# Attention phase: row maxima transposed once and split into high and low parts from PSUM, causal mask products cut into 64-row halves, and the small constant buffers reshaped to match

A Trainium2 kernel in raw Bass, reviewed for correctness before it was run.

## The reference

~~~python
import numpy as np
import jax
import jax.numpy as jnp
def _softmax(x, axis=-1):
    return jax.nn.softmax(x, axis=axis)
def _gelu(x):
    return jax.nn.gelu(x, approximate=True)
def _silu(x):
    return jax.nn.silu(x)
def _sigmoid(x):
    return jax.nn.sigmoid(x)
def _layernorm(x, axis=-1, eps=1e-05):
    m = jnp.mean(x, axis=axis, keepdims=True)
    v = jnp.var(x, axis=axis, keepdims=True)
    return (x - m) / jnp.sqrt(v + eps)
def _scatter_add(tgt, idx, src, axis=0):
    return tgt.at[idx].add(src)
def _segment_sum(src, seg, n):
    return jax.ops.segment_sum(src, seg, n)
kernel_name = 'mk_seq_postln_d1_jaxref_r8_c61703'
def setup_inputs(seed: int=0):
    np.random.seed(seed)
    _w = jnp.asarray
    def _L0_attn_setup():
        import jax, jax.numpy as jnp
        import numpy as np
        D_MODEL = 256
        N_HEADS = 16
        HEAD_DIM = D_MODEL // N_HEADS
        ROPE_THETA = 10000.0
        BATCH = 2
        SEQ_LEN = 256
        def _apply_rope(x):
            S = x.shape[2]
            inv_freq = 1.0 / ROPE_THETA ** (jnp.arange(0, HEAD_DIM, 2, dtype=jnp.float32) / HEAD_DIM)
            t = jnp.arange(S, dtype=jnp.float32)
            freqs = jnp.outer(t, inv_freq)
            cos = jnp.cos(freqs)
            sin = jnp.sin(freqs)
            x1 = x[..., 0::2]
            x2 = x[..., 1::2]
            rot = jnp.stack([x1 * cos - x2 * sin, x1 * sin + x2 * cos], axis=-1)
            return rot.reshape(x.shape)
        key = jax.random.key(seed)
        ks = jax.random.split(key, 5)
        scale = 1.0 / np.sqrt(D_MODEL)
        x = jax.random.normal(ks[0], (BATCH, SEQ_LEN, D_MODEL), dtype=jnp.float32)
        Wq = jax.random.normal(ks[1], (D_MODEL, D_MODEL), dtype=jnp.float32) * scale
        Wk = jax.random.normal(ks[2], (D_MODEL, D_MODEL), dtype=jnp.float32) * scale
        Wv = jax.random.normal(ks[3], (D_MODEL, D_MODEL), dtype=jnp.float32) * scale
        Wo = jax.random.normal(ks[4], (D_MODEL, D_MODEL), dtype=jnp.float32) * scale
        return {'x': x, 'Wq': Wq, 'Wk': Wk, 'Wv': Wv, 'Wo': Wo}
    _L0_attn_in = _L0_attn_setup()
    def _L0_ffn_setup():
        import jax, jax.numpy as jnp
        import numpy as np
        def _sparsify_2to4(h):
            B, S, I = h.shape
            g = h.reshape(B, S, I // 4, 4)
            a = jnp.abs(g)
            _, idx = jax.lax.top_k(a, 2)
            pos = jnp.arange(4)
            mask = (pos == idx[..., 0:1]) | (pos == idx[..., 1:2])
            return (g * mask.astype(g.dtype)).reshape(B, S, I)
        key = jax.random.key(seed)
        k1, k2, k3, k4 = jax.random.split(key, 4)
        B, S, H, I = (4, 256, 256, 1024)
        x = jax.random.normal(k1, (B, S, H), dtype=jnp.float32)
        w_gate = jax.random.normal(k2, (H, I), dtype=jnp.float32) / np.sqrt(H)
        w_up = jax.random.normal(k3, (H, I), dtype=jnp.float32) / np.sqrt(H)
        w_down = jax.random.normal(k4, (I, H), dtype=jnp.float32) / np.sqrt(I)
        return {'x': x, 'w_gate': w_gate, 'w_up': w_up, 'w_down': w_down}
    _L0_ffn_in = _L0_ffn_setup()
    _d = {'L0_attn_x': _L0_attn_in['x'], 'L0_attn_Wq': _L0_attn_in['Wq'], 'L0_attn_Wk': _L0_attn_in['Wk'], 'L0_attn_Wv': _L0_attn_in['Wv'], 'L0_attn_Wo': _L0_attn_in['Wo'], 'L0_ffn_w_gate': _L0_ffn_in['w_gate'], 'L0_ffn_w_up': _L0_ffn_in['w_up'], 'L0_ffn_w_down': _L0_ffn_in['w_down']}
    _x0 = _d['L0_attn_x']
    _d['L0_attn_x'] = jax.random.normal(jax.random.fold_in(jax.random.key(seed), 1), (8, 512, 256), dtype=_x0.dtype)
    del _x0
    return _d
def reference(L0_attn_x, L0_attn_Wq, L0_attn_Wk, L0_attn_Wv, L0_attn_Wo, L0_ffn_w_gate, L0_ffn_w_up, L0_ffn_w_down):
    def _L0_attn_ref(x, Wq, Wk, Wv, Wo):
        import jax, jax.numpy as jnp
        import numpy as np
        D_MODEL = 256
        N_HEADS = 16
        HEAD_DIM = D_MODEL // N_HEADS
        ROPE_THETA = 10000.0
        BATCH = 2
        SEQ_LEN = 256
        def _apply_rope(x):
            S = x.shape[2]
            inv_freq = 1.0 / ROPE_THETA ** (jnp.arange(0, HEAD_DIM, 2, dtype=jnp.float32) / HEAD_DIM)
            t = jnp.arange(S, dtype=jnp.float32)
            freqs = jnp.outer(t, inv_freq)
            cos = jnp.cos(freqs)
            sin = jnp.sin(freqs)
            x1 = x[..., 0::2]
            x2 = x[..., 1::2]
            rot = jnp.stack([x1 * cos - x2 * sin, x1 * sin + x2 * cos], axis=-1)
            return rot.reshape(x.shape)
        B, S, _ = x.shape
        q = (x @ Wq.T).reshape(B, S, N_HEADS, HEAD_DIM).transpose(0, 2, 1, 3)
        k = (x @ Wk.T).reshape(B, S, N_HEADS, HEAD_DIM).transpose(0, 2, 1, 3)
        v = (x @ Wv.T).reshape(B, S, N_HEADS, HEAD_DIM).transpose(0, 2, 1, 3)
        q = _apply_rope(q)
        k = _apply_rope(k)
        scores = jnp.einsum('bhqd,bhkd->bhqk', q, k) / np.sqrt(HEAD_DIM).astype(np.float32)
        causal = jnp.tril(jnp.ones((S, S), dtype=bool))
        scores = jnp.where(causal, scores, -jnp.inf)
        attn = jax.nn.softmax(scores, axis=-1)
        out = jnp.einsum('bhqk,bhkd->bhqd', attn, v)
        out = out.transpose(0, 2, 1, 3).reshape(B, S, N_HEADS * HEAD_DIM)
        return out @ Wo.T
    def _L0_ffn_ref(x, w_gate, w_up, w_down):
        import jax, jax.numpy as jnp
        import numpy as np
        def _sparsify_2to4(h):
            B, S, I = h.shape
            g = h.reshape(B, S, I // 4, 4)
            a = jnp.abs(g)
            _, idx = jax.lax.top_k(a, 2)
            pos = jnp.arange(4)
            mask = (pos == idx[..., 0:1]) | (pos == idx[..., 1:2])
            return (g * mask.astype(g.dtype)).reshape(B, S, I)
        h = jax.nn.silu(jnp.einsum('bsh,hi->bsi', x, w_gate)) * jnp.einsum('bsh,hi->bsi', x, w_up)
        h_sparse = _sparsify_2to4(h)
        return jnp.einsum('bsi,ih->bsh', h_sparse, w_down)
    x = L0_attn_x
    x = _layernorm(x + _L0_attn_ref(x, L0_attn_Wq, L0_attn_Wk, L0_attn_Wv, L0_attn_Wo), axis=-1)
    x = _layernorm(x + _L0_ffn_ref(x, L0_ffn_w_gate, L0_ffn_w_up, L0_ffn_w_down), axis=-1)
    return x
_drawn_inputs = setup_inputs
def setup_inputs(seed=0):
    import zlib
    import numpy as np
    out = dict(_drawn_inputs(seed))
    spreads = {}
    factors = {}
    for name, (base, spread) in spreads.items():
        noise = np.random.default_rng([zlib.crc32(name.encode()), seed]).standard_normal(out[name].shape)
        drawn = base * np.exp(spread * noise) if base else spread * noise
        out[name] = jnp.asarray(drawn.astype(out[name].dtype))
    for name, factor in factors.items():
        out[name] = (out[name] * factor).astype(out[name].dtype)
    return out
~~~

## The kernel before

This version passed the check below.

Parts that the change does not touch are left out, as marked.

~~~python
from contextlib import ExitStack
import concourse.bass as bass
from concourse import mybir
f32 = mybir.dt.float32
f32r = mybir.dt.float32r
bf16 = mybir.dt.bfloat16
ALU = mybir.AluOpType
ACT = mybir.ActivationFunctionType
AX = mybir.AxisListType
P = 128
B, S, D = 8, 512, 256
H, DH = 16, 16
I = 1024
NT = S // P
NC = D // P
HH = H // 2
EPS = 1e-5
NEG = -1e30
G4 = 4
NG = H // G4
ROWS = 64
ROWS_MAX = 3 * DH
ROWS_EXP = 3 * DH + 2
SLOTS = 20
STEPS = 20
FILLS = 20
Q3, Q02, Q1 = range(3)
FILL_KIND = [(0, Q3), (0, Q02), (1, Q3), (1, Q02), (0, Q1)]
FILL_AT = -25
WTILE = [0, 2, 1, 3]
WIN = 3
FIRST = {Q3: 9, Q02: 2, Q1: 6}
MISC = [
# ... lines 34 to 37 left out
BANK = {(op, i): n % 3 for n, (op, i, _) in enumerate(MISC)}
T_PART = [0, 2, 1, 3]
V_FIRST, V_LAST = 0, 3
PV_FIRST_AT, PV_REST_AT = 3, 6
ROPE_AT = [-49, -49, -48, -47, -47, -46, -45, -45, -44, -44, -43, -43]
SPLIT_AT = [-54, -53]
QUARTER_AT = [-32, -30, -25, -20]
# ... lines 45 to 49 left out
LN_AT = [47, 48]
G_FROM, G_TO = -50, SLOTS * (B - 1) + 51
WARM_FROM, WARM, WARM_END = SLOTS * (B - 1), 2, 24
def slot_of(op, b, i):
# ... lines 54 to 60 left out
    return SLOTS * b + at
def batch_at(g, at):
    b, r = divmod(g - at, SLOTS)
    return b if r == 0 and 0 <= b < B else None
def batches_of(g, op, i, later=0):
    return [b for b in range(B) if slot_of(op, b, i) + later == g]
def misc_at(g):
# ... lines 68 to 76 left out
USES = bank_uses()
# ... lines 78 to 81 left out
class Shared:
    def __init__(self, nc, ctx):
        def sb(name, shape, dt=f32):
            return ctx.enter_context(nc.sbuf_tensor(name, shape, dt))
        def stack(pair):
            flat = pair[:].rearrange("p l c k q -> p (l c k q)")
            return flat.rearrange("p (hh n) -> p hh n", n=S)
# ... lines 89 to 94 left out
        self.x1_out = ctx.enter_context(nc.semaphore("x1_out"))
# ... lines 96 to 98 left out
        self.weights_in = ctx.enter_context(nc.semaphore("ffn_weights_in"))
        self.xr_in = ctx.enter_context(nc.semaphore("xr_in"))
        self.w_parts = ctx.enter_context(nc.semaphore("w_parts"))
# ... lines 102 to 109 left out
def attention_phase(nc, x, xT, wqkvT, woT, cos, sin, ffn_weights, q_parts, k_parts, x1, shared):
    ctx = ExitStack()
    with ctx:
        def sb(name, shape, dt=f32):
            return ctx.enter_context(nc.sbuf_tensor(name, shape, dt))
        def sem(name):
            return ctx.enter_context(nc.semaphore(name))
        wqkv_h = sb("wqkv_h", [P, NC, 3 * D], f32r)
        wqkv_l = sb("wqkv_l", [P, NC, 3 * D], f32r)
        wo_h = sb("wo_h", [P, NC, D], f32r)
        wo_l = sb("wo_l", [P, NC, D], f32r)
        cos_sb = sb("cos_sb", [P, NT, 2, DH])
        sin_sb = sb("sin_sb", [P, NT, 2, DH])
        ident = shared.ident
        ident_b = sb("ident_b", [P, P], bf16)
        mask_b = sb("mask_b", [P, 2, P], bf16)
        mhalf = sb("mhalf", [P, NT])
        ones = sb("ones", [2, S])
        xT_sb = shared.xT_sb
        xh = [shared.xh0, sb("xh1", [P, NC, S], f32r)]
        xl = [sb(f"xl{i}", [P, NC, S], f32r) for i in range(2)]
        qk_raw = shared.qk_raw
        rope_s = sb("rope_s", [P, 2 * D])
        qk_rot = shared.qk_rot
        part_h = sb("part_h", [P, 4, S], f32r)
        part_l = sb("part_l", [P, 4, S], f32r)
        q_st = [shared.q_st0, sb("q_st1", [P, HH, S], f32r)[:]]
        k_st = [shared.k_st0, sb("k_st1", [P, HH, S], f32r)[:]]
        v_sb = [shared.v_sb0, sb("v_sb1", [P, NT, H, 32])]
        bmax = sb("bmax", [P, H, NT * WIN])
        nmax = sb("nmax", [P, H, NT])
        nmax_h = sb("nmax_h", [P, H, NT], f32r)
        nmax2 = sb("nmax2", [P, NT, 2 * H])
        nmaxT = sb("nmaxT", [2 * H, S], f32r)
        prob0 = sb("prob0", [P, G4, S])
        prob13 = sb("prob13", [P, G4, S])
        prob2 = sb("prob2", [P, G4, 2 * P])
        oT_sb = [sb(f"oT_sb{i}", [P, NG, S]) for i in range(2)]
        rden = sb("rden", [P, NT, H, 1])
        attn = sb("attn", [P, NT, D])
        aT_h = sb("aT_h", [P, NC, S], f32r)
        aT_l = sb("aT_l", [P, NC, S], f32r)
        y_sb = shared.y_sb
# ... lines 153 to 157 left out
        mx_ps = ctx.enter_context(nc.psum_tensor("mx_ps", [P, 2, S], f32))
        ex_ps = ctx.enter_context(nc.psum_tensor("ex_ps", [P, 2, S], f32))
        pv_ps = ctx.enter_context(nc.psum_tensor("pv_ps", [P, S], f32))
        mi_ps = [ctx.enter_context(nc.psum_tensor(f"mi_ps{i}", [P, S], f32)) for i in range(3)]
# ... lines 162 to 173 left out
        mi_full = [sem(f"mi_full{i}") for i in range(3)]
        mi_ev = [sem(f"mi_ev{i}") for i in range(3)]
        rope = sem("rope")
        qkT_h = sem("qkT_h")
        spill = [sem(f"spill{i}") for i in range(2)]
        stack = [[sem(f"stack{par}{j}") for j in range(NG)] for par in range(2)]
        mx_done = sem("mx_done")
        mx_read = sem("mx_read")
        nm = sem("nm")
        nm_dma = sem("nm_dma")
        ex_done = sem("ex_done")
        ex_act = sem("ex_act")
        masked = sem("masked")
        pv_done = sem("pv_done")
        oT_ev = sem("oT_ev")
        rden_s = sem("rden_s")
        aT_hs = sem("aT_hs")
        stat = sem("stat")
        mv = sem("mv")
# ... lines 193 to 195 left out
        PER_SPILL, PER_STACK, PER_NM = 4 * 16, 8 * 16, 4 * 16
        PV_PER, MASKS, LN_PER = 2 * NG, 4 * NG, 4
        def bank_of(op, i):
            return mi_ps[BANK[op, i]]
        def wait_made(engine, op, b, i):
            engine.wait_ge(mi_full[BANK[op, i]], USES[op, b, i])
        def wait_evacuated(engine, op, b, i):
            engine.wait_ge(mi_ev[BANK[op, i]], USES[op, b, i])
        def fill_banks(b, f):
            return ex_ps if b == 0 and f % 2 else mx_ps
        raw_qk = prob0[:, 0:NC, :]
# ... lines 207 to 233 left out
        def _(sp):
# ... lines 235 to 239 left out
            for dst, src in ((cos_sb, cos), (sin_sb, sin)):
                sp.dma_start(dst[:], src.rearrange("(t p) a d -> p t a d", p=P)).then_inc(w_in, 16)
            sp.wait_ge(ones_s, 1)
            for par in range(2):
                for hp in range(2):
                    lo = ROWS * hp + ROWS_MAX
                    sp.dma_start(k_st[par][lo:lo + 2].bitcast(f32),
                                 ones[:, None, :].broadcast_to([2, HH, S])).then_inc(ones_in, 16)
            def load_xT(b):
                sp.wait_ge(x_split, 2 * b)
# ... lines 250 to 261 left out
            def fill_stack(b, j):
# ... lines 263 to 266 left out
                for dst, parts, places in ((q_st[b % 2], q_parts[b % 2], ((0, 0, 2 * DH), (2 * DH, DH, DH))),
                                           (k_st[b % 2], k_parts[b % 2], ((0, 0, DH), (DH, 0, 2 * DH)))):
                    for hp in range(2):
                        src = parts.rearrange("(hh hp) r n -> hp r hh n", hp=2)[hp]
                        for to, at, n in places:
                            lo = ROWS * hp + to
                            sp.dma_start(dst[lo:lo + n, hh].bitcast(f32), src[at:at + n, hh]).then_inc(stack[b % 2][j], 16)
            def place_maxima(b):
                wait_evacuated(sp, "nm", b, 0)
                if b >= 2:
                    sp.wait_ge(ex_done, STEPS * (b - 1))
                for hp in range(2):
                    for e in range(2):
                        row, at = HH * (2 * hp + e), ROWS * hp + ROWS_MAX + e
                        sp.dma_start(q_st[b % 2][at:at + 1].bitcast(f32),
                                     nmaxT[row:row + HH].bitcast(f32)).then_inc(nm_dma, 16)
            def load_x(b):
                if b > 0:
                    sp.wait_ge(x1_out, 16 * b)
                sp.dma_start(y_sb[:], x[b].rearrange("(t p) d -> p t d", p=P)).then_inc(x_in, 16)
            def store_x1(b):
                sp.wait_ge(ln, NT * (b + 1))
                sp.dma_start(x1[b].rearrange("(t p) d -> p t d", p=P), y_sb[:]).then_inc(x1_out, 16)
            def load_ffn_weights():
                sp.wait_ge(pv_done, PV_PER * (B - 1))
                for dst, src in zip(shared.raw_weights(), ffn_weights):
                    sp.dma_start(dst, src).then_inc(shared.weights_in, 16)
                sp.wait_ge(x1_out, 16)
                sp.dma_start(shared.xr(), x1[0].rearrange("(t p) d -> p t d", p=P)).then_inc(shared.xr_in, 16)
# ... lines 296 to 313 left out
                if (b := batch_at(g, 49)) is not None:
                    store_x1(b)
                if g == SLOTS * (B - 1) + 2:
                    load_ffn_weights()
        @block.gpsimd
        def _(pool):
            nc.gpsimd.memset(ident[:], 0.0).then_inc(const_s, 1)
            nc.gpsimd.memset(mask_b[:], 0.0).then_inc(const_s, 1)
            nc.gpsimd.memset(mhalf[:], -0.5).then_inc(const_s, 1)
            pool.wait_ge(const_s, 3)
            nc.gpsimd.affine_select(out=ident[:], in_=ident[:], compare_op=ALU.not_equal, fill=1.0, base=0,
                                    pattern=[[-1, P]], channel_multiplier=1).then_inc(const_s, 1)
            nc.gpsimd.affine_select(out=mask_b[:], in_=mask_b[:], compare_op=ALU.is_ge, fill=NEG, base=0,
                                    pattern=[[0, 2], [-1, P]], channel_multiplier=1).then_inc(const_s, 1)
            pool.wait_ge(const_s, 5)
            nc.gpsimd.tensor_copy(ident_b[:], ident[:]).then_inc(idb_s, 1)
            for i in range(2):
                nc.gpsimd.memset(v_sb[i][:], 1.0).then_inc(v_ones, 1)
            def split_high(b):
                pool.wait_ge(xT_in, 16 * (b + 1))
                if b >= 2:
                    wait_made(pool, "V", b - 2, V_LAST)
                nc.gpsimd.tensor_scalar(xh[b % 2][:], xT_sb[:], 1.0, None, ALU.mult).then_inc(x_split, 1)
            def split_low(b):
                pool.wait_ge(x_split, 2 * b + 1)
                nc.gpsimd.tensor_tensor(xl[b % 2][:], xT_sb[:], xh[b % 2][:].bitcast(f32),
                                        ALU.subtract).then_inc(x_split, 1)
            def keep_causal(block, n):
                nc.gpsimd.affine_select(out=block, in_=block, compare_op=ALU.is_ge, fill=0.0, base=0,
                                        pattern=[[0, n], [1, P]], channel_multiplier=-1).then_inc(masked, 1)
            def mask(b, n):
                s = n % 5
                if s in (1, 3, 4):
                    pool.wait_ge(ex_act, STEPS * b + n + 1)
                if s == 1:
                    keep_causal(prob0[:, :, 0:P], G4)
# ... lines 350 to 354 left out
            def layer_norm(b):
                pool.wait_ge(mv, NT * (b + 1))
                if b > 0:
                    pool.wait_ge(ln, NT * b)
                nc.gpsimd.tensor_scalar(vare[:], meanvar[:, :, 1], EPS, None, ALU.add).then_inc(rs, 1)
                pool.wait_ge(rs, LN_PER * b + 1)
                nc.gpsimd.tensor_tensor(rstd[:], vare[:], mhalf[:], ALU.pow).then_inc(rs, 1)
                pool.wait_ge(rs, LN_PER * b + 2)
                nc.gpsimd.tensor_tensor(mrstd[:], meanvar[:, :, 0], rstd[:], ALU.mult).then_inc(rs, 1)
                pool.wait_ge(rs, LN_PER * b + 3)
                nc.gpsimd.tensor_scalar(mrstd[:], mrstd[:], -1.0, None, ALU.mult).then_inc(rs, 1)
            split_high(1)
            split_low(1)
# ... lines 368 to 380 left out
        def _(act):
            act.wait_ge(xT_in, 16)
            nc.scalar.activation(xh[0][:], xT_sb[:], ACT.Copy).then_inc(x_split, 1)
            act.wait_ge(w_in, 5 * 16)
            nc.scalar.activation(wqkv_h[:, :, 0:S], raw_qk, ACT.Copy).then_inc(w_high, 1)
            nc.scalar.activation(wqkv_h[:, :, S:], raw_v, ACT.Copy).then_inc(w_high, 1)
            nc.scalar.activation(wo_h[:], raw_o, ACT.Copy).then_inc(w_high, 1)
            def ev_qk(b, t):
                wait_made(act, "QK", b, t)
                if NT * b + t >= 2:
                    act.wait_ge(rope, 3 * (NT * b + t - 2) + 2)
                nc.scalar.activation(qk_raw[:, t % 2, :], bank_of("QK", t)[:], ACT.Copy).then_inc(
                    mi_ev[BANK["QK", t]], 1)
            def ev_v(b, t):
# ... lines 395 to 399 left out
                nc.scalar.activation(v_sb[b % 2][:, t, :, 0:DH],
                                     bank_of("V", t)[:, 0:D].rearrange("p (h d) -> p h d", h=H),
                                     ACT.Copy).then_inc(mi_ev[BANK["V", t]], 1)
            def high_qkT(b, i):
                wait_made(act, "T", b, i)
                if b > 0 and i % 2 == 0:
                    act.wait_ge(spill[i // 2], PER_SPILL * b)
                nc.scalar.activation(part_h[:, i, :], bank_of("T", i)[:], ACT.Copy).then_inc(qkT_h, 1)
            def ev_nm(b):
                wait_made(act, "nm", b, 0)
                if b > 0:
                    act.wait_ge(nm_dma, PER_NM * b)
                nc.scalar.activation(nmaxT[:], bank_of("nm", 0)[0:2 * H, :], ACT.Copy).then_inc(
                    mi_ev[BANK["nm", 0]], 1)
            def high_aT(b, c):
                wait_made(act, "aT", b, c)
                if b > 0:
                    wait_made(act, "Wo", b - 1, 1)
                nc.scalar.activation(aT_h[:, c, :], bank_of("aT", c)[:], ACT.Copy).then_inc(aT_hs, 1)
            def exp_step(b, n):
                j, s = divmod(n, 5)
                act.wait_ge(ex_done, STEPS * b + n + 1)
                before = PV_PER * b + 2 * j
                if before:
                    act.wait_ge(pv_done, before - 1 if s < 2 else before)
                out = (prob0[:, 0:2, :], prob0[:, 2:4, :], prob13[:, 0:2, :], prob13[:, 2:4, :],
                       prob2[:].rearrange("p (hp r) n -> p hp (r n)", hp=2))[s]
                nc.scalar.activation(out, ex_ps[:], ACT.Exp).then_inc(ex_act, 1)
            def ev_oT(b, j):
                act.wait_ge(pv_done, PV_PER * b + 2 * j + 2)
                if j == 0 and b > 1:
                    for t in range(NT):
                        wait_made(act, "O", b - 2, t)
                nc.scalar.activation(oT_sb[b % 2][:, j, :], pv_ps[:], ACT.Copy).then_inc(oT_ev, 1)
            def apply_norm(b, u):
                act.wait_ge(rs, LN_PER * (b + 1))
# ... lines 436 to 451 left out
                        high_aT(b, i)
                for j in range(NG):
                    if (b := batch_at(g, 5 * j + PV_REST_AT)) is not None:
                        ev_oT(b, j)
                for u in range(2):
                    if (b := batch_at(g, LN_AT[u])) is not None:
                        apply_norm(b, u)
        @block.vector
        def _(dve):
            nc.vector.memset(ones[:], 1.0).then_inc(ones_s, 1)
            nc.vector.memset(bmax[:], NEG).then_inc(bmax_set, 1)
            dve.wait_ge(x_split, 1)
            nc.vector.tensor_tensor(xl[0][:], xT_sb[:], xh[0][:].bitcast(f32), ALU.subtract).then_inc(x_split, 1)
            dve.wait_ge(w_high, 1)
            nc.vector.tensor_tensor(wqkv_l[:, :, 0:S], raw_qk, wqkv_h[:, :, 0:S].bitcast(f32),
                                    ALU.subtract).then_inc(w_low, 1)
            dve.wait_ge(w_high, 2)
            nc.vector.tensor_tensor(wqkv_l[:, :, S:], raw_v, wqkv_h[:, :, S:].bitcast(f32),
                                    ALU.subtract).then_inc(w_low, 1)
            dve.wait_ge(w_high, 3)
            nc.vector.tensor_tensor(wo_l[:], raw_o, wo_h[:].bitcast(f32), ALU.subtract).then_inc(w_low, 1)
            def block_max(b, f):
                j, (pair, kind) = f // 5, FILL_KIND[f % 5]
                dve.wait_ge(mx_done, FILLS * b + f + 1)
                if b == 0 and f == 0:
                    dve.wait_ge(bmax_set, 1)
                at = FIRST[kind]
                if kind == Q1:
                    out = bmax[:, 4 * j:4 * j + 4, at:at + 2].rearrange("p (r hp) n -> p hp r n", hp=2)
                    src = fill_banks(b, f)[:].rearrange("p hp (r n k) -> p hp r n k", r=2, n=2)
                else:
                    n = {Q3: 1, Q02: 4}[kind]
                    head = 4 * j + 2 * pair
                    out = bmax[:, head:head + 2, at:at + n]
                    src = fill_banks(b, f)[:].rearrange("p hp (n k) -> p hp n k", n=n)
                nc.vector.tensor_reduce(out=out, in_=src, axis=AX.X, op=ALU.max).then_inc(mx_read, 1)
            def negate_max(b):
                dve.wait_ge(mx_read, FILLS * (b + 1))
                nc.vector.tensor_reduce(out=nmax[:], in_=bmax[:].rearrange("p h (w s) -> p h w s", w=NT),
                                        axis=AX.X, op=ALU.max, negate=True).then_inc(nm, 1)
                dve.wait_ge(nm, 4 * b + 1)
                nc.vector.tensor_copy(nmax_h[:], nmax[:]).then_inc(nm, 1)
                dve.wait_ge(nm, 4 * b + 2)
                if b > 0:
                    wait_made(dve, "nm", b - 1, 0)
                view = nmax2[:].rearrange("p w (hp e hh) -> p e hp hh w", hp=2, e=2)
                src = [a.rearrange("p (hh hp) w -> p hp hh w", hp=2) for a in (nmax[:], nmax_h[:].bitcast(f32))]
                nc.vector.tensor_copy(view[:, 0], src[1]).then_inc(nm, 1)
                nc.vector.tensor_tensor(view[:, 1], src[0], src[1], ALU.subtract).then_inc(nm, 1)
            def low_qkT(b, i):
                dve.wait_ge(qkT_h, NT * b + i + 1)
                if b > 0 and i % 2 == 0:
                    dve.wait_ge(spill[i // 2], PER_SPILL * b)
                nc.vector.tensor_tensor(part_l[:, i, :], bank_of("T", i)[:], part_h[:, i, :].bitcast(f32),
                                        ALU.subtract).then_inc(mi_ev[BANK["T", i]], 1)
            def normalise(b, t):
                o = bank_of("O", t)[:].rearrange("p (h c) -> p h c", h=H)
                wait_made(dve, "O", b, t)
# ... lines 510 to 516 left out
            def low_aT(b, c):
                dve.wait_ge(aT_hs, NC * b + c + 1)
                nc.vector.tensor_tensor(aT_l[:, c, :], bank_of("aT", c)[:], aT_h[:, c, :].bitcast(f32),
                                        ALU.subtract).then_inc(mi_ev[BANK["aT", c]], 1)
            def residual(b, u):
                wait_made(dve, "Wo", b, u)
                dve.wait_ge(x_in, 16 * (b + 1))
                y = y_sb[:, 2 * u:2 * u + 2, :]
                nc.vector.tensor_tensor(y, bank_of("Wo", u)[:].rearrange("p (t d) -> p t d", t=2), y,
                                        ALU.add).then_inc(mi_ev[BANK["Wo", u]], 1)
            def statistics(b, u):
                wait_evacuated(dve, "Wo", b, u)
# ... lines 529 to 544 left out
            def split_ffn_weight(n):
# ... lines 546 to 550 left out
                dve.wait_ge(shared.w_parts, 2 * n + 1)
                nc.vector.tensor_tensor(low, raw, high.bitcast(f32), ALU.subtract).then_inc(shared.w_parts, 1)
            for g in range(G_FROM, G_TO):
                b, f = divmod(g - FILL_AT, SLOTS)
# ... lines 555 to 557 left out
                    negate_max(b)
                for t in range(NT):
                    for b in batches_of(g, "QK", t):
                        if b < 2:
                            for k in range(3):
                                rope_op(dve, nc.vector, b, 3 * t + k)
                for i in range(4):
                    for b in batches_of(g, "T", i, later=1):
                        low_qkT(b, i)
                for t in range(NT):
                    for b in batches_of(g, "O", t, later=1):
                        normalise(b, t)
                for c in range(NC):
                    for b in batches_of(g, "aT", c, later=1):
                        low_aT(b, c)
                for u in range(2):
                    for b in batches_of(g, "Wo", u, later=1):
                        residual(b, u)
                        statistics(b, u)
# ... lines 577 to 581 left out
        def _(pe):
            def start_bank(op, b, i):
                before = USES[op, b, i] - 1
                if before:
                    pe.wait_ge(mi_ev[BANK[op, i]], before)
                return bank_of(op, i)
            def three_terms(out, lh, ll, rh, rl):
# ... lines 589 to 610 left out
            def transpose_qk(b, i):
                out, n = start_bank("T", b, i), T_PART[i]
                if i == 0:
                    pe.wait_ge(rope, 3 * NT * (b + 1))
                for t in range(NT):
                    last = nc.tensor.transpose(out[:, P * t:P * t + P], qk_rot[:, t, P * n:P * n + P], ident[:])
                last.then_inc(mi_full[BANK["T", i]], 1)
            def transpose_maxima(b):
                out = start_bank("nm", b, 0)
                pe.wait_ge(nm, 4 * (b + 1))
                for w, t in enumerate(WTILE):
                    last = nc.tensor.transpose(out[0:2 * H, P * t:P * t + P], nmax2[:, w, :], ident[:])
                last.then_inc(mi_full[BANK["nm", 0]], 1)
            def output_heads(b, t):
                out = start_bank("O", b, t)
                if t == 0:
                    pe.wait_ge(oT_ev, NG * (b + 1))
                for j in range(NG):
                    last = nc.tensor.transpose(out[:, P * j:P * j + P], oT_sb[b % 2][:, j, P * t:P * t + P], ident[:])
                last.then_inc(mi_full[BANK["O", t]], 1)
            def output_transposes(b, c):
                out = start_bank("aT", b, c)
# ... lines 633 to 635 left out
                for t in range(NT):
                    last = nc.tensor.transpose(out[:, P * t:P * t + P], attn[:, t, P * c:P * c + P], ident[:])
                last.then_inc(mi_full[BANK["aT", c]], 1)
            def output_product(b, u):
                out = start_bank("Wo", b, u)
# ... lines 641 to 645 left out
                for v in range(2):
                    tok = slice(P * (2 * u + v), P * (2 * u + v) + P)
                    last = three_terms(out[:, D * v:D * v + D], lambda c: aT_h[:, c, tok], lambda c: aT_l[:, c, tok],
                                       lambda c: wo_h[:, c, :], lambda c: wo_l[:, c, :])
                last.then_inc(mi_full[BANK["Wo", u]], 1)
            def max_masks(b, f):
                kind = FILL_KIND[f % 5][1]
                before = FILLS * b + f - (1 if b == 0 else 0)
                if before > 0:
                    pe.wait_ge(mx_read, before)
                first, step = {Q3: (3, 1), Q02: (0, 3), Q1: (1, 2)}[kind]
                for hp in range(2):
                    diagonals = fill_banks(b, f)[:, hp, :].rearrange("p (n k) -> p n k", n=NT)[:, first:NT:step, :]
                    nc.tensor.matmul(diagonals, ident_b[:], mask_b[:, 0:1 if kind == Q3 else 2, :], start=True,
                                     stop=False, skip_group_check=True)
            def max_scores(b, f):
                j, (pair, kind) = f // 5, FILL_KIND[f % 5]
                hh, par = 2 * j + pair, b % 2
                if f % 5 == 0:
                    pe.wait_ge(stack[b % 2][f // 5], PER_STACK * (b // 2 + 1))
                def scores(at, hh, qt):
                    for hp in range(2):
                        rows = slice(ROWS * hp, ROWS * hp + ROWS_MAX)
                        last = nc.tensor.matmul(fill_banks(b, f)[:, hp, at:at + (qt + 1) * P],
# ... lines 670 to 682 left out
            def score_step(b, n):
# ... lines 684 to 687 left out
                if n == 0:
                    pe.wait_ge(nm_dma, PER_NM * (b + 1))
                    pe.wait_ge(ones_in, 4 * 16)
                def scores(at, hh, kt):
                    for hp in range(2):
                        rows = slice(ROWS * hp, ROWS * hp + ROWS_EXP)
# ... lines 694 to 719 left out
            def pv_rest(b, j):
                pe.wait_ge(masked, MASKS * b + 4 * j + 4)
                pv_product(b, j, 1, lambda g: prob13[:, g, 0:3 * P])
                pv_product(b, j, 3, lambda g: prob13[:, g, 3 * P:])
                pv_product(b, j, 2, lambda g: prob2[:, 2 * (g % 2) + g // 2, :]).then_inc(pv_done, 1)
            def stay_warm(n):
                pe.wait_ge(mx_read, FILLS * B)
                for _ in range(n):
                    nc.tensor.matmul(mx_ps[:, 0, :], wqkv_h[:, 0, 0:P], wqkv_h[:, 0, 0:S], start=True, stop=True)
            pe.wait_ge(idb_s, 1)
            for g in range(G_FROM, G_TO):
                b, f = divmod(g - FILL_AT, SLOTS)
                if 0 <= b < B:
                    max_scores(b, f)
                if 0 <= g < SLOTS * B:
                    score_step(g // SLOTS, g % SLOTS)
                for j in range(NG):
                    if (b := batch_at(g, 5 * j + PV_FIRST_AT)) is not None:
                        pv_first(b, j)
# ... lines 739 to 761 left out
NK = I // P
HALVES = NK // 4
CMP = 10
HIGHS = 2 * HALVES
LN_STEPS = 4
DOWN_AFTER = {5: (0,), 6: (1,), 7: (2, 3)}
XT_AFTER = {1: 0, 5: 1}
def ffn_phase(nc, x1, out, shared):
    ctx = ExitStack()
    with ctx:
        def sb(name, shape, dt=f32):
            return ctx.enter_context(nc.sbuf_tensor(name, shape, dt))
        def sem(name):
            return ctx.enter_context(nc.semaphore(name))
        def ps(name, shape):
            return ctx.enter_context(nc.psum_tensor(name, shape, f32))
# ... lines 778 to 834 left out
        def _(sp):
# ... lines 836 to 838 left out
            def load_y(b, par):
                sp.dma_start(y_sb[par], x1[b].rearrange("(t p) d -> p t d", p=P)).then_inc(y_in, 16)
            def iteration(b, par, X=True, Dn=True):
                if Dn and not (isinstance(b, int) and b == B - 1):
                    sp.wait_ge(y_in, 16 * (b + 1))
# ... lines 844 to 861 left out
        @block.gpsimd
        def _(pool):
            nc.gpsimd.memset(mhalf[:], -0.5).then_inc(const_s, 1)
            pool.wait_ge(const_s, 1)
            def low_hm(b, par):
                pool.wait_ge(hm_hs, HIGHS * b + 2)
                nc.gpsimd.tensor_tensor(hm_l[par][:, 0:4, :], h[0][:], hm_h[par][:, 0:4, :].bitcast(f32),
                                        ALU.subtract).then_inc(hm_ls[0], 1)
            def layer_norm(b, par):
                wait_apart(pool, spare_pool, mv, NT * (b + 1))
                nc.gpsimd.tensor_scalar(vare[:], meanvar[par][:, :, 1], EPS, None, ALU.add).then_inc(rs, 1)
                pool.wait_ge(rs, LN_STEPS * b + 1)
                nc.gpsimd.tensor_tensor(rstd[par][:], vare[:], mhalf[:], ALU.pow).then_inc(rs, 1)
                pool.wait_ge(rs, LN_STEPS * b + 2)
                nc.gpsimd.tensor_tensor(mrstd[par][:], meanvar[par][:, :, 0], rstd[par][:], ALU.mult).then_inc(rs, 1)
                wait_apart(pool, spare_pool, rs, LN_STEPS * b + 3)
                nc.gpsimd.tensor_scalar(mrstd[par][:], mrstd[par][:], -1.0, None, ALU.mult).then_inc(rs, 1)
            low_hm(0, 0)
            with pool.Fori(0, 3) as i:
# ... lines 881 to 888 left out
        def _(act):
            raw = shared.raw_weights()
            def high_down(a):
                nc.scalar.activation(wd_h[:, 4 * a:4 * a + 4, :].rearrange("p k d -> p (k d)"), raw[2 + a],
                                     ACT.Copy).then_inc(w_high, 1)
            def high_x(b, c, par):
                act.wait_ge(xt_done, NC * b + c + 1)
                nc.scalar.activation(xh[par][:, c, :], x_bank(b, c), ACT.Copy).then_inc(xt_h, 1)
            def silu(b, k):
                act.wait_ge(g_done, NK * b + k + 1)
# ... lines 899 to 906 left out
            def high_hm(b, a, par):
                for r in range(2):
                    act.wait_ge(cmp_s, CMP * (HALVES * b + a) + 9 + r)
                    nc.scalar.activation(hm_h[par][:, 4 * a + 2 * r:4 * a + 2 * r + 2, :], h[a][:, 2 * r:2 * r + 2, :],
                                         ACT.Copy).then_inc(hm_hs, 1)
            def apply_norm(b, par):
                act.wait_ge(rs, LN_STEPS * (b + 1))
                for t in range(NT):
                    nc.scalar.activation(y_sb[par][:, t, :], y_sb[par][:, t, :], ACT.Identity, bias=mrstd[par][:, t:t + 1],
                                         scale=rstd[par][:, t:t + 1]).then_inc(ln, 1)
            def iteration(b, par, G=True, X=True, Dn=True, norm=True):
                if G:
                    for k in range(NK):
# ... lines 920 to 949 left out
        def _(dve):
            raw = shared.raw_weights()
            def low_down(a):
                dve.wait_ge(w_high, 1 + a)
                nc.vector.tensor_tensor(wd_l[:, 4 * a:4 * a + 4, :].rearrange("p k d -> p (k d)"), raw[2 + a],
                                        wd_h[:, 4 * a:4 * a + 4, :].rearrange("p k d -> p (k d)").bitcast(f32),
                                        ALU.subtract).then_inc(w_low, 1)
            def low_x(b, c, par):
                dve.wait_ge(xt_h, NC * b + c + 1)
                nc.vector.tensor_tensor(xl[par][:, c, :], x_bank(b, c), xh[par][:, c, :].bitcast(f32),
                                        ALU.subtract).then_inc(xt_l, 1)
            def product(b, k):
                dve.wait_ge(silu_s, NK * b + k + 1)
# ... lines 963 to 967 left out
            def compare(b, a, q):
                base = CMP * (HALVES * b + a)
                m = mag[:].rearrange("p (r e) n -> p r e n", r=2)
                if q == 0:
                    dve.wait_ge(mag_s, HALVES * b + a + 1)
                    if not (isinstance(b, int) and b == 0 and a == 0):
                        dve.wait_ge(cmp_s, base)
                    nc.vector.tensor_tensor(ext[:, 1:3, :], m[:, :, 0], m[:, :, 1], ALU.max).then_inc(cmp_s, 1)
                    nc.vector.tensor_tensor(ext[:, 0:4:3, :], m[:, :, 0], m[:, :, 1], ALU.min).then_inc(cmp_s, 1)
                elif q == 1:
                    nc.vector.tensor_tensor(win[:, :, 0], m[:, :, 0], m[:, :, 1], ALU.is_ge).then_inc(cmp_s, 1)
                    dve.wait_ge(cmp_s, base + 3)
                    nc.vector.tensor_scalar(win[:, :, 1], win[:, :, 0], -1.0, 1.0, ALU.mult,
                                            ALU.add).then_inc(cmp_s, 1)
                    nc.vector.tensor_tensor(lim[:, 0:2, :], ext[:, 0:2, :], ext[:, 2:4, :],
                                            ALU.is_ge).then_inc(cmp_s, 1)
                    dve.wait_ge(cmp_s, base + 5)
                    nc.vector.tensor_scalar(lim[:, 2:4, :], lim[:, 0:2, :], -1.0, 1.0, ALU.mult,
                                            ALU.add).then_inc(cmp_s, 1)
                elif q == 2:
                    dve.wait_ge(cmp_s, base + 6)
                    nc.vector.tensor_tensor(win[:], win[:], lim[:, 1:3, None, :].broadcast_to([P, 2, 2, S]),
                                            ALU.min).then_inc(cmp_s, 1)
                    dve.wait_ge(cmp_s, base + 7)
                    nc.vector.tensor_tensor(win[:], win[:], lim[:, 0:4:3, None, :].broadcast_to([P, 2, 2, S]),
                                            ALU.max).then_inc(cmp_s, 1)
                else:
                    dve.wait_ge(cmp_s, base + 8)
                    for r in range(2):
                        nc.vector.tensor_tensor(h[a][:, 2 * r:2 * r + 2, :], h[a][:, 2 * r:2 * r + 2, :],
                                                win[:, r], ALU.mult).then_inc(cmp_s, 1)
            def low_hm(b, par):
                for r in range(2):
                    k = 4 + 2 * r
                    dve.wait_ge(hm_hs, HIGHS * b + 3 + r)
                    nc.vector.tensor_tensor(hm_l[par][:, k:k + 2, :], h[1][:, 2 * r:2 * r + 2, :],
                                            hm_h[par][:, k:k + 2, :].bitcast(f32), ALU.subtract).then_inc(hm_ls[1], 1)
            def residual(b, t, par):
                dve.wait_ge(d_done, NT * b + t + 1)
# ... lines 1007 to 1131 left out
def build(nc, x, xT, wqkvT, woT, wg, wu, wd, cos, sin, out):
    q_parts = nc.dram_tensor("q_parts", (2, H, 2 * DH, S), f32, kind="Internal").ap()
    k_parts = nc.dram_tensor("k_parts", (2, H, 2 * DH, S), f32, kind="Internal").ap()
    x1 = nc.dram_tensor("x1", (B, S, D), f32, kind="Internal").ap()
# ... lines 1136 to 1142 left out
def kernel(**inputs):
# ... lines 1144 to 1163 left out
    args = [nc.dram_tensor(n, v.shape, mybir.dt.from_np(v.dtype), kind="ExternalInput").ap()
            for n, v in arrays.items()]
    out = nc.dram_tensor("out", (B, S, D), f32, kind="ExternalOutput").ap()
# ... lines 1167 to 1170 left out
~~~

## The change

The change shortens the path that turns block maxima into the two extra rows of the stacked queries. The vector engine now only negates the maxima. The tensor engine transposes them directly, the scalar engine takes the rounded high part from PSUM, and the vector engine subtracts to get the low part.
The mask products that open each maxima bank now use 64-row operands, so each half of the head pair stays on the row strip that its scores use. The ones buffer shares the storage of the low maxima, and the block maxima are stored parity-first so that no reordering copy is needed.

~~~diff
--- before.py
+++ after.py
@@ -120,12 +120,11 @@
         wo_l = sb("wo_l", [P, NC, D], f32r)
         cos_sb = sb("cos_sb", [P, NT, 2, DH])
         sin_sb = sb("sin_sb", [P, NT, 2, DH])
         ident = shared.ident
-        ident_b = sb("ident_b", [P, P], bf16)
+        half_id = sb("half_id", [P, 2, P], bf16)
         mask_b = sb("mask_b", [P, 2, P], bf16)
         mhalf = sb("mhalf", [P, NT])
-        ones = sb("ones", [2, S])
         xT_sb = shared.xT_sb
         xh = [shared.xh0, sb("xh1", [P, NC, S], f32r)]
         xl = [sb(f"xl{i}", [P, NC, S], f32r) for i in range(2)]
         qk_raw = shared.qk_raw
@@ -135,13 +134,13 @@
         part_l = sb("part_l", [P, 4, S], f32r)
         q_st = [shared.q_st0, sb("q_st1", [P, HH, S], f32r)[:]]
         k_st = [shared.k_st0, sb("k_st1", [P, HH, S], f32r)[:]]
         v_sb = [shared.v_sb0, sb("v_sb1", [P, NT, H, 32])]
-        bmax = sb("bmax", [P, H, NT * WIN])
+        bmax = sb("bmax", [P, 2, HH, NT * WIN])
         nmax = sb("nmax", [P, H, NT])
-        nmax_h = sb("nmax_h", [P, H, NT], f32r)
-        nmax2 = sb("nmax2", [P, NT, 2 * H])
-        nmaxT = sb("nmaxT", [2 * H, S], f32r)
+        nmaxT_h = sb("nmaxT_h", [H, S], f32r)
+        nmaxT_l = sb("nmaxT_l", [H, S], f32r)
+        ones = nmaxT_l[0:2].bitcast(f32)
         prob0 = sb("prob0", [P, G4, S])
         prob13 = sb("prob13", [P, G4, S])
         prob2 = sb("prob2", [P, G4, 2 * P])
         oT_sb = [sb(f"oT_sb{i}", [P, NG, S]) for i in range(2)]
@@ -179,8 +178,9 @@
         stack = [[sem(f"stack{par}{j}") for j in range(NG)] for par in range(2)]
         mx_done = sem("mx_done")
         mx_read = sem("mx_read")
         nm = sem("nm")
+        nm_h = sem("nm_h")
         nm_dma = sem("nm_dma")
         ex_done = sem("ex_done")
         ex_act = sem("ex_act")
         masked = sem("masked")
@@ -276,11 +276,11 @@
                 if b >= 2:
                     sp.wait_ge(ex_done, STEPS * (b - 1))
                 for hp in range(2):
                     for e in range(2):
-                        row, at = HH * (2 * hp + e), ROWS * hp + ROWS_MAX + e
+                        at, maxima = ROWS * hp + ROWS_MAX + e, (nmaxT_h, nmaxT_l)[e]
                         sp.dma_start(q_st[b % 2][at:at + 1].bitcast(f32),
-                                     nmaxT[row:row + HH].bitcast(f32)).then_inc(nm_dma, 16)
+                                     maxima[HH * hp:HH * hp + HH].bitcast(f32)).then_inc(nm_dma, 16)
             def load_x(b):
                 if b > 0:
                     sp.wait_ge(x1_out, 16 * b)
                 sp.dma_start(y_sb[:], x[b].rearrange("(t p) d -> p t d", p=P)).then_inc(x_in, 16)
@@ -319,15 +319,22 @@
         def _(pool):
             nc.gpsimd.memset(ident[:], 0.0).then_inc(const_s, 1)
             nc.gpsimd.memset(mask_b[:], 0.0).then_inc(const_s, 1)
             nc.gpsimd.memset(mhalf[:], -0.5).then_inc(const_s, 1)
-            pool.wait_ge(const_s, 3)
+            nc.gpsimd.memset(half_id[:], 0.0).then_inc(const_s, 1)
+            pool.wait_ge(const_s, 4)
             nc.gpsimd.affine_select(out=ident[:], in_=ident[:], compare_op=ALU.not_equal, fill=1.0, base=0,
                                     pattern=[[-1, P]], channel_multiplier=1).then_inc(const_s, 1)
-            nc.gpsimd.affine_select(out=mask_b[:], in_=mask_b[:], compare_op=ALU.is_ge, fill=NEG, base=0,
-                                    pattern=[[0, 2], [-1, P]], channel_multiplier=1).then_inc(const_s, 1)
-            pool.wait_ge(const_s, 5)
-            nc.gpsimd.tensor_copy(ident_b[:], ident[:]).then_inc(idb_s, 1)
+            for hp in range(2):
+                rows = slice(ROWS * hp, ROWS * hp + ROWS)
+                pool.wait_ge(const_s, 5)
+                if hp:
+                    pool.wait_ge(idb_s, 2)
+                nc.gpsimd.affine_select(out=mask_b[rows], in_=mask_b[rows], compare_op=ALU.is_ge, fill=NEG, base=0,
+                                        pattern=[[0, 2], [-1, P]], channel_multiplier=1).then_inc(idb_s, 1)
+                nc.gpsimd.affine_select(out=half_id[rows], in_=half_id[rows], compare_op=ALU.not_equal, fill=1.0,
+                                        base=0, pattern=[[ROWS, 2], [-1, P]], channel_multiplier=1).then_inc(idb_s, 1)
+            pool.wait_ge(idb_s, 4)
             for i in range(2):
                 nc.gpsimd.memset(v_sb[i][:], 1.0).then_inc(v_ones, 1)
             def split_high(b):
                 pool.wait_ge(xT_in, 16 * (b + 1))
@@ -408,10 +415,9 @@
             def ev_nm(b):
                 wait_made(act, "nm", b, 0)
                 if b > 0:
                     act.wait_ge(nm_dma, PER_NM * b)
-                nc.scalar.activation(nmaxT[:], bank_of("nm", 0)[0:2 * H, :], ACT.Copy).then_inc(
-                    mi_ev[BANK["nm", 0]], 1)
+                nc.scalar.activation(nmaxT_h[:], bank_of("nm", 0)[0:H, :], ACT.Copy).then_inc(nm_h, 1)
             def high_aT(b, c):
                 wait_made(act, "aT", b, c)
                 if b > 0:
                     wait_made(act, "Wo", b - 1, 1)
@@ -457,9 +463,9 @@
                     if (b := batch_at(g, LN_AT[u])) is not None:
                         apply_norm(b, u)
         @block.vector
         def _(dve):
-            nc.vector.memset(ones[:], 1.0).then_inc(ones_s, 1)
+            nc.vector.memset(ones, 1.0).then_inc(ones_s, 1)
             nc.vector.memset(bmax[:], NEG).then_inc(bmax_set, 1)
             dve.wait_ge(x_split, 1)
             nc.vector.tensor_tensor(xl[0][:], xT_sb[:], xh[0][:].bitcast(f32), ALU.subtract).then_inc(x_split, 1)
             dve.wait_ge(w_high, 1)
@@ -474,31 +480,33 @@
                 j, (pair, kind) = f // 5, FILL_KIND[f % 5]
                 dve.wait_ge(mx_done, FILLS * b + f + 1)
                 if b == 0 and f == 0:
                     dve.wait_ge(bmax_set, 1)
+                elif f == 0:
+                    dve.wait_ge(nm, b)
                 at = FIRST[kind]
                 if kind == Q1:
-                    out = bmax[:, 4 * j:4 * j + 4, at:at + 2].rearrange("p (r hp) n -> p hp r n", hp=2)
+                    out = bmax[:, :, 2 * j:2 * j + 2, at:at + 2]
                     src = fill_banks(b, f)[:].rearrange("p hp (r n k) -> p hp r n k", r=2, n=2)
                 else:
                     n = {Q3: 1, Q02: 4}[kind]
-                    head = 4 * j + 2 * pair
-                    out = bmax[:, head:head + 2, at:at + n]
+                    out = bmax[:, :, 2 * j + pair, at:at + n]
                     src = fill_banks(b, f)[:].rearrange("p hp (n k) -> p hp n k", n=n)
                 nc.vector.tensor_reduce(out=out, in_=src, axis=AX.X, op=ALU.max).then_inc(mx_read, 1)
             def negate_max(b):
                 dve.wait_ge(mx_read, FILLS * (b + 1))
-                nc.vector.tensor_reduce(out=nmax[:], in_=bmax[:].rearrange("p h (w s) -> p h w s", w=NT),
-                                        axis=AX.X, op=ALU.max, negate=True).then_inc(nm, 1)
-                dve.wait_ge(nm, 4 * b + 1)
-                nc.vector.tensor_copy(nmax_h[:], nmax[:]).then_inc(nm, 1)
-                dve.wait_ge(nm, 4 * b + 2)
                 if b > 0:
                     wait_made(dve, "nm", b - 1, 0)
-                view = nmax2[:].rearrange("p w (hp e hh) -> p e hp hh w", hp=2, e=2)
-                src = [a.rearrange("p (hh hp) w -> p hp hh w", hp=2) for a in (nmax[:], nmax_h[:].bitcast(f32))]
-                nc.vector.tensor_copy(view[:, 0], src[1]).then_inc(nm, 1)
-                nc.vector.tensor_tensor(view[:, 1], src[0], src[1], ALU.subtract).then_inc(nm, 1)
+                nc.vector.tensor_reduce(out=nmax[:], in_=bmax[:].rearrange("p hp hh (w s) -> p (hp hh) w s", w=NT),
+                                        axis=AX.X, op=ALU.max, negate=True).then_inc(nm, 1)
+            def low_nm(b):
+                dve.wait_ge(nm_h, b + 1)
+                if b > 0:
+                    dve.wait_ge(nm_dma, PER_NM * b)
+                else:
+                    dve.wait_ge(ones_in, 4 * 16)
+                nc.vector.tensor_tensor(nmaxT_l[:], bank_of("nm", 0)[0:H, :], nmaxT_h[:].bitcast(f32),
+                                        ALU.subtract).then_inc(mi_ev[BANK["nm", 0]], 1)
             def low_qkT(b, i):
                 dve.wait_ge(qkT_h, NT * b + i + 1)
                 if b > 0 and i % 2 == 0:
                     dve.wait_ge(spill[i // 2], PER_SPILL * b)
@@ -563,8 +571,10 @@
                                 rope_op(dve, nc.vector, b, 3 * t + k)
                 for i in range(4):
                     for b in batches_of(g, "T", i, later=1):
                         low_qkT(b, i)
+                for b in batches_of(g, "nm", 0, later=1):
+                    low_nm(b)
                 for t in range(NT):
                     for b in batches_of(g, "O", t, later=1):
                         normalise(b, t)
                 for c in range(NC):
@@ -616,11 +626,11 @@
                     last = nc.tensor.transpose(out[:, P * t:P * t + P], qk_rot[:, t, P * n:P * n + P], ident[:])
                 last.then_inc(mi_full[BANK["T", i]], 1)
             def transpose_maxima(b):
                 out = start_bank("nm", b, 0)
-                pe.wait_ge(nm, 4 * (b + 1))
+                pe.wait_ge(nm, b + 1)
                 for w, t in enumerate(WTILE):
-                    last = nc.tensor.transpose(out[0:2 * H, P * t:P * t + P], nmax2[:, w, :], ident[:])
+                    last = nc.tensor.transpose(out[0:H, P * t:P * t + P], nmax[:, :, w], ident[:])
                 last.then_inc(mi_full[BANK["nm", 0]], 1)
             def output_heads(b, t):
                 out = start_bank("O", b, t)
                 if t == 0:
@@ -653,12 +663,15 @@
                 before = FILLS * b + f - (1 if b == 0 else 0)
                 if before > 0:
                     pe.wait_ge(mx_read, before)
                 first, step = {Q3: (3, 1), Q02: (0, 3), Q1: (1, 2)}[kind]
-                for hp in range(2):
-                    diagonals = fill_banks(b, f)[:, hp, :].rearrange("p (n k) -> p n k", n=NT)[:, first:NT:step, :]
-                    nc.tensor.matmul(diagonals, ident_b[:], mask_b[:, 0:1 if kind == Q3 else 2, :], start=True,
-                                     stop=False, skip_group_check=True)
+                n = 1 if kind == Q3 else 2
+                for half in range(2):
+                    for hp in range(2):
+                        rows = slice(ROWS * hp, ROWS * hp + ROWS)
+                        blocks = fill_banks(b, f)[:, hp, :].rearrange("p (n k) -> p n k", n=NT)[:, first:NT:step, ROWS * half:]
+                        nc.tensor.matmul(blocks, half_id[rows, half, :], mask_b[rows, 0:n, 0:P - ROWS * half],
+                                         start=half == 0, stop=False, skip_group_check=True)
             def max_scores(b, f):
                 j, (pair, kind) = f // 5, FILL_KIND[f % 5]
                 hh, par = 2 * j + pair, b % 2
                 if f % 5 == 0:
@@ -725,9 +738,9 @@
             def stay_warm(n):
                 pe.wait_ge(mx_read, FILLS * B)
                 for _ in range(n):
                     nc.tensor.matmul(mx_ps[:, 0, :], wqkv_h[:, 0, 0:P], wqkv_h[:, 0, 0:S], start=True, stop=True)
-            pe.wait_ge(idb_s, 1)
+            pe.wait_ge(idb_s, 4)
             for g in range(G_FROM, G_TO):
                 b, f = divmod(g - FILL_AT, SLOTS)
                 if 0 <= b < B:
                     max_scores(b, f)
~~~

## The check

The check is the build for the chip, then a run in the instruction-level simulator with its race detector on. The run must end, and the outputs must be finite and agree with the reference within bounds. The ways it can end:

A. it passes
B. a data race: two accesses to the same memory (SBUF, PSUM or DRAM) that nothing orders, a PSUM bank conflict among them
C. a semaphore race: a wait that different increments can meet, or an increment or clear that is not ordered with a wait and can change what the wait sees
D. deadlock or hang: instructions wait on each other for ever, whether the build finds the cycle, the simulator stops, or the run times out
E. NaN or inf turns up in an output or on the way
F. wrong values: finite, but they differ from the reference by more than the check allows
G. a read of memory that was never written or still holds another tile's data, or an access out of bounds
H. the build refuses the kernel: no space, an operand or instruction that the hardware rules do not allow, or a check of the builder such as low-precision accumulation
I. the chip stops the program with an error

## The review, before the run

**Maxima chain.** `nm` now rises once per batch. `transpose_maxima` waits for `nm >= b + 1`, and `block_max` waits for `nm >= b` at `f == 0`, so batch b cannot overwrite `bmax` while the previous `negate_max` reads it. `nmax` is rewritten only after `wait_made(dve, "nm", b - 1, 0)`, which covers the tensor engine's reads of it. All counts agree.

**PSUM bank of `nm`.** The tensor engine writes it and signals `mi_full`. ACT reads it and signals `nm_h`. DVE waits for `nm_h >= b + 1`, reads it and makes the single `mi_ev` increment. The two readers are therefore never in the bank together, and `USES` still matches one evacuation per use. This is the pattern `high_qkT`/`low_qkT` already follows.

**`nmaxT_h` and `nmaxT_l`.** `place_maxima` waits for `mi_ev`, which follows `low_nm`, which follows `ev_nm`, so both sources are ready. Both writers wait for `nm_dma >= PER_NM * b`, and four DMAs at 16 give 64 per batch. Rows `HH * hp` to `HH * hp + HH` match the `(hp hh)` order of `nmax`.

**`ones` alias.** `ones` is rows 0 and 1 of `nmaxT_l`. The first overwrite is `low_nm(0)`, behind `dve.wait_ge(ones_in, 4 * 16)`. Two parities times two `hp` DMAs at 16 make exactly 64. Later batches follow in DVE order.

**Layout.** The old head index was `4*j + 2*pair + hp`; the new index is `[hp, 2*j + pair]`. For Q1 the output is `[P, 2, 2, 2]` in (hp, r, n) order, as the source is. Merging `(hp hh)` is legal, with strides 96 and 12. `nmax[:, :, w]` is `[128, 16]` with a step of four elements, and the output is `out[0:H]`; both are legal shapes.

**Mask products.** `half_id[64*hp + r, half, m]` is 1 where `m = r + 64*half`, and `mask_b[64*hp + r, :, j]` is NEG where `j > r`. Half 0 writes the full 128-column blocks, right for rows 0–63 and zero for rows 64–127. Half 1 adds at columns 64–127, where row `64 + r` gets NEG for `j > r`. Together they form the causal triangle.

Only half 0 has `start`, and it sets the bits on every column that half 1 touches. The Trainium skill's PSUM page says a matmul without the first flag adds where the bit is set, so this accumulates. Each `hp` has its own bank and its own row strip, the strip the scores use too, so two row tiles never meet in one bank. Zero times the finite NEG stays zero.

**Constants.** Four memsets and one select take `const_s` to 5; four selects take `idb_s` to 4. The tensor engine waits for 4, which implies the identity as well.

**Deadlock.** DVE gains one wait on ACT, one slot after the transposes. ACT's `ev_nm` needs only the tensor engine and earlier DMAs. In DVE order `negate_max` precedes `low_nm`, and `block_max` of a slot precedes it too, so the tensor engine can reach that point. SP's `place_maxima` now waits on DVE, but the stack loads it might hold back belong to later slots.

**Space.** The removed buffers took 5120 bytes per partition and the new ones take 4608. One semaphore is added.

**Least trust.** The place is `affine_select` on `mask_b[rows]` and `half_id[rows]` at partition 64, which is right only if the channel count starts at the slice. Were it absolute, rows 0–63 of the odd heads would lose their diagonal mask. The maximum would then cover extra keys, which softmax tolerates, because `keep_causal` still zeroes the probabilities. The outputs would stay within bounds. The omitted ACT and SP loop lines are the other unknown, as they fix the slots of `ev_nm` and `place_maxima`.

A 86%, B 4%, C 1%, D 3%, E 1%, F 2%, G 1%, H 2%, I 0%

Forecast: A

## The result

The version passed the check. It also gave the right result on a Trainium2 chip.

## An earlier try

An earlier version of this change failed with a data race:

~~~text
RaceCondition: Single-core race (core 0)
WRITE(bmax) without proper synchronization with prior op READ(bmax) which is DVE instruction #85, but this WRITE is only synchronized with DVE instructions through #84.
Prior Instruction I-2246 : DVE TensorReduce wait:S[mi_full2]>=8 out=[dt.float32@nmax_set:[[64, 128], [1, 64]]] in=[dt.float32@bmax_set:[[192, 128], [3, 64], [1, 3]]] op=AluOpType.max axis=AxisListType.X negate=True  update:S[nm]++1
Current Instruction I-2248 : DVE TensorReduce wait:S[mx_done]>=41 out=[dt.float32@bmax_set+9:[[192, 128], [96, 2]]] in=[dt.float32@mx_ps_set:[[1024, 128], [512, 2], [1, 512]]] op=AluOpType.max axis=AxisListType.X  update:S[mx_read]++1
~~~

From that version to this one:

~~~diff
--- before.py
+++ after.py
@@ -475,18 +475,20 @@
             nc.vector.tensor_tensor(wqkv_l[:, :, S:], raw_v, wqkv_h[:, :, S:].bitcast(f32),
                                     ALU.subtract).then_inc(w_low, 1)
             dve.wait_ge(w_high, 3)
             nc.vector.tensor_tensor(wo_l[:], raw_o, wo_h[:].bitcast(f32), ALU.subtract).then_inc(w_low, 1)
             def block_max(b, f):
                 j, (pair, kind) = f // 5, FILL_KIND[f % 5]
                 dve.wait_ge(mx_done, FILLS * b + f + 1)
                 if b == 0 and f == 0:
                     dve.wait_ge(bmax_set, 1)
+                elif f == 0:
+                    dve.wait_ge(nm, b)
                 at = FIRST[kind]
                 if kind == Q1:
                     out = bmax[:, :, 2 * j:2 * j + 2, at:at + 2]
                     src = fill_banks(b, f)[:].rearrange("p hp (r n k) -> p hp r n k", r=2, n=2)
                 else:
                     n = {Q3: 1, Q02: 4}[kind]
                     out = bmax[:, :, 2 * j + pair, at:at + n]
                     src = fill_banks(b, f)[:].rearrange("p hp (n k) -> p hp n k", n=n)
                 nc.vector.tensor_reduce(out=out, in_=src, axis=AX.X, op=ALU.max).then_inc(mx_read, 1)
~~~

## Why

**The `bmax` reuse decides it.** `negate_max(b - 1)` reads all of `bmax`, and `block_max(b, 0)` is the first write of the next batch. Both run on the vector engine. The old `negate_max` waited for its own reduce with `dve.wait_ge(nm, 4 * b + 1)`, so every later vector instruction started after that read had completed.

The change moves the split out of `negate_max`, and that wait goes with it. In the pair that the earlier try reports, nothing then held the next write behind the read except program order.

The earlier try shows that this is not enough. Its report names the write with `wait:S[mx_done]>=41`. Since the wait is `FILLS * b + f + 1`, 41 is b = 2, f = 0, so the read is that of `negate_max(1)`.

The printed waits explain why the write is ordered only up to the instruction before the read. The matmul behind `mx_done` 41 waits in `max_masks` for `mx_read` 40. The last of those increments comes from `block_max(1, 19)`, which precedes the reduce. The chain through the tensor engine therefore stops one step short.

The version here adds `elif f == 0:` with `dve.wait_ge(nm, b)`. The reduce itself raises `nm` once per batch, so a value of b means batch b − 1 has been read. Later fills of the batch follow that wait in vector order. The two versions differ in these two lines only.

**The `nm` bank.** ACT reads it first and raises `nm_h`. The vector engine waits with `dve.wait_ge(nm_h, b + 1)`, reads, and makes the one `mi_ev` increment. The tensor engine cannot refill the bank before both reads are done. Leaving `mi_ev` on the ACT copy would have freed the bank before `low_nm` read it (not run).

**`nmax`.** The reduce is behind `wait_made(dve, "nm", b - 1, 0)`, so the previous transposes have finished with it. In the old code this wait protected `nmax2`. It is not the sole protection: `low_nm(b - 1)`, earlier in vector order, waits for `nm_h`, which ACT raises behind the same transposes.

**`ones` inside `nmaxT_l`.** The first overwrite is `low_nm(0)`, behind `dve.wait_ge(ones_in, 4 * 16)`. Four DMAs of 16 make 64. Later batches wait for `nm_dma`, also 64 per batch. With the first wait, the rows of ones in `k_st` cannot take low parts of maxima.

**Mask products.** Half 0 opens each bank with `start=half == 0` and covers every column that half 1 adds to. The Trainium skill's PSUM page says that a first-flag matmul clears the written-bits of its whole bank on the 32-partition quadrants it writes, here all four. A start on both halves would make the following score matmul overwrite, rather than add to, the mask in columns 0–63 of each masked block, and half 1 would itself overwrite half 0 in columns 64–127 (not run). Each `hp` keeps its own bank and its own 64-row strip.

**Numerics.** High plus low restores the negated maximum, and both rows meet ones in `k_st`. A small error there shifts a whole score row, which softmax cancels.

**Not settled.** The evidence does not show why the report first appears at batch 2 and not at batch 1. Passing outputs also do not prove the mask constants exact, because a maximum over extra keys is cancelled by the normalisation and `keep_causal` zeroes the probabilities. The slots in the omitted lines are not shown; that they work is known from the run having passed.

## On a chip

The version also gave the right result on a Trainium2 chip, so nothing shown is open on the values it produced. The Trainium skill's VectorE page reports stale same-engine reads when no wait separates two vector instructions; it measures read-after-write, so whether the earlier try's write-after-read would have gone wrong on silicon is not shown.

## The review in hindsight

The forecast was right, and the deciding step was in its first paragraph: "`block_max` waits for `nm >= b` at `f == 0`, so batch b cannot overwrite `bmax` while the previous `negate_max` reads it." That is exactly the access pair the earlier try raced on, and the wait named is exactly what was added.

The review accepted the wait without saying why vector program order and the `mx_done` chain would not have sufficed. Following `mx_read` through `max_masks` shows that the chain ends at the last `block_max`, one instruction before the reduce. This is a gap in explanation only.

Its place of least trust, `affine_select` at partition 64, did not fail the check. Its own argument, that a wrong mask there would stay within bounds, means the pass does not confirm the constants either.

## What to carry to other kernels

When a change removes an intermediate step on one engine, list the buffers that the removed waits also protected. A wait written for a read-after-write may have been ordering a later overwrite as well, as the old wait on `nm` did for `bmax`. Follow any chain through another engine to the exact increment it starts from: here it covered the last writer but not the reader after it.
